# Graph network layer: edge messages, sums per node, normalised node update

A Trainium2 kernel in raw Bass, and a series of changes to it. Each change is traced through the code, then its result is given.

The kernel runs a software pipeline over 49 edge steps of 512 edges and 49 node steps of 1024 nodes; in `WHOLE` mode the node steps trail the edge steps by `NODE_LAG`, and the middle iterations form a hardware loop. GpSimd gathers the two end rows of each edge. VectorE takes the normalisation statistics, ScalarE normalises, applies the activations and copies PSUM out, and TensorE does the transposes and products. SyncE and ScalarE queue the loads and stores, and SBUF buffers rotate in rings of two or four. Everything between engines is ordered by counting semaphores, with most waits' counts computed from the step number; the PSUM tensors `ps_t`, `ps_hid`, `ps_upd`, `ps_e` and `ps_f` are shared by several stages.

## The inputs

The reference program's inputs, by name, type and shape:

~~~text
x: float32 [50000, 128]
src: int32 [25000]
dst: int32 [25000]
edge_attr_32: float32 [25000, 32]
node_vec: float32 [50000]
L0_gnn_mW1: float32 [290, 128]
L0_gnn_mb1: float32 [128]
L0_gnn_mW2: float32 [128, 128]
L0_gnn_mb2: float32 [128]
L0_gnn_uW1: float32 [257, 128]
L0_gnn_ub1: float32 [128]
L0_gnn_uW2: float32 [128, 128]
L0_gnn_ub2: float32 [128]
L0_gnn_ln_gamma: float32 [128]
L0_gnn_ln_beta: float32 [128]
~~~

## The kernel

This version passes the check below. Parts that the changes do not touch are left out, as marked.

~~~python
from contextlib import ExitStack
from itertools import count
import concourse.bass as bass
from concourse import mybir
P = 128
H = 128
EDGE_DIM = 32
NODES = 50000
EDGES = 25000
EPS = 1e-5
E_TILES = 4
E_STEP = E_TILES * P
EDGE_STEPS = -(-EDGES // E_STEP)
EDGES_PAD = EDGE_STEPS * E_STEP
EDGE_PAIRS = -(-EDGE_STEPS // 2)
EDGE_COLS = EDGES_PAD // P
N_TILES = 8
N_STEP = N_TILES * P
NODE_STEPS = -(-NODES // N_STEP)
NODES_PAD = NODE_STEPS * N_STEP
NODE_BLOCKS = NODE_STEPS * N_TILES
ROW = H + 1
FEAT = EDGE_DIM + 2
COORDS = 2 * E_TILES
MSG_ROW = H + 1
WINDOW = 112
SEARCH = 256
PER_LANE = 4
LANES = NODE_BLOCKS // PER_LANE
LANE_EDGES = PER_LANE * E_STEP // N_TILES
SEEN = LANE_EDGES + 2 * SEARCH
MSG_ROWS = EDGES_PAD + P
NO_NODE = NODES_PAD + N_STEP
TABLE_STEPS = -(-(NO_NODE + 1 + P) // N_STEP)
TABLE_ROWS = TABLE_STEPS * N_STEP
DUMMY = TABLE_ROWS - P
RING = 4
EARLY_TILES = 3
NODE_LAG = 4
BEFORE_FLAG = 1
MAGIC = 0x5F3759DF
ROOT_SCALE, ROOT_A, ROOT_B = 0.7233932484367724, (-3.0692141, 2.756387), (-0.65370209, 0.8934843)
C_IDENT, C_LOWER = 0, P
C_BOUND = 2 * P
C_SEARCH = C_BOUND + PER_LANE + 1
C_BASE = C_SEARCH + PER_LANE + 1
C_DUMMY = C_BASE + NODE_BLOCKS
C_COLS = C_DUMMY + 1
WHOLE, EDGES_ONLY, NODES_ONLY = "whole", "edges", "nodes"
def wait(eng, semaphore, count):
    if isinstance(count, int) and count <= 0:
        return
    eng.wait_ge(semaphore, count)
def wait_apart(eng, semaphore, count, passed):
    if isinstance(count, int) and count <= 0:
        return
    eng.wait_ge(semaphore, count)
    eng.sem_inc(passed, 1)
class Step:
    def __init__(self, n, phase, quarter):
        self.n = n
        self.slot = phase % RING
        self.fills4 = quarter + phase // RING
        self.half = phase % 2
        self.fills2 = 2 * quarter + phase // 2
    def pair(self):
        return self.fills2
class Iteration:
    def __init__(self, mode, phase, quarter):
        self.mode = mode
        self.phase, self.quarter = phase, quarter
        self.n = RING * quarter + phase
        self.edges, self.nodes = mode != NODES_ONLY, mode != EDGES_ONLY
        self.lag = NODE_LAG if mode == WHOLE else RING
    def _step(self, shift, steps, present):
        n = self.n + shift
        if not present or (isinstance(n, int) and not 0 <= n < steps):
            return None
        return Step(n, self.phase + shift, self.quarter)
    def edge(self, shift):
        return self._step(shift, EDGE_STEPS, self.edges)
    def node(self, shift):
        return self._step(shift - self.lag, NODE_STEPS, self.nodes)
    def edges_upto(self, shift):
        if not self.edges:
            return EDGE_STEPS
        n = self.n + shift + 1
        return min(max(n, 0), EDGE_STEPS) if isinstance(n, int) else n
    def nodes_upto(self, shift):
        if not self.nodes:
            return 0
        n = self.n - self.lag + shift + 1
        return min(max(n, 0), NODE_STEPS) if isinstance(n, int) else n
    def begins_nodes(self):
        return isinstance(self.n, int) and self.n == (BEFORE_FLAG if self.mode == WHOLE else 0)
    def stats_before(self):
        return self.n + (EDGE_STEPS - 1 if self.mode == NODES_ONLY else 0)
PIPELINES = {WHOLE: (11, 47, NODE_STEPS + NODE_LAG + 2),
             EDGES_ONLY: (8, 44, EDGE_STEPS + 3),
             NODES_ONLY: (8, 48, NODE_STEPS + RING + 2)}
def run_pipeline(eng, mode, body, begin=0):
    first, last, total = PIPELINES[mode]
    for n in range(begin, first):
        body(Iteration(mode, n % RING, n // RING))
    with eng.Fori(first // RING, last // RING) as quarter:
        for phase in range(first % RING, first % RING + RING):
            body(Iteration(mode, phase, quarter))
    for n in range(last, total):
        body(Iteration(mode, n % RING, n // RING))
def gnn_layer(nc, rows, x_steps, ends, dst_all, dst_seen, attr, node_vec, mW1, mb1, mW2, mb2, uW1, ub1, uW2, ub2,
              gamma, beta, consts, iota_row, out):
    f32, bf16, i32 = mybir.dt.float32, mybir.dt.bfloat16, mybir.dt.int32
    ALU, ACT, AX = mybir.AluOpType, mybir.ActivationFunctionType, mybir.AxisListType
# ... lines 114 to 118 left out
    msgs = nc.dram_tensor("msgs", (MSG_ROWS, MSG_ROW), f32, kind="Internal").ap()
    msgs_v = msgs[0:EDGES_PAD, :].rearrange("(s p t) f -> s p t f", p=P, t=E_TILES)
    first_dram = nc.dram_tensor("first_dram", (LANES, PER_LANE), i32, kind="Internal").ap()
    table = nc.dram_tensor("table", (TABLE_ROWS, H), f32, kind="Internal").ap()
# ... lines 123 to 125 left out
    with ctx:
        def sb(name, shape, dt=f32):
            return ctx.enter_context(nc.sbuf_tensor(name, shape, dt))
        def pb(name, shape, dt=f32):
            return ctx.enter_context(nc.psum_tensor(name, shape, dt))
        def sem(name):
            return ctx.enter_context(nc.semaphore(name))
        const = sb("const_sb", [P, C_COLS])
        ident, lower = const[:, C_IDENT:C_IDENT + P], const[:, C_LOWER:C_LOWER + P]
        bound = const[0:LANES, C_BOUND:C_BOUND + PER_LANE + 1]
        search_from = const[0:LANES, C_SEARCH:C_SEARCH + PER_LANE + 1]
        dummy_row = const[:, C_DUMMY:C_DUMMY + 1]
        w_src, w_dst, w_feat = sb("w_src", [P, H]), sb("w_dst", [P, H]), sb("w_feat", [P, H])
        w_node, w_agg, w_msg, w_msg_t = sb("w_node", [P, H]), sb("w_agg", [P, H]), sb("w_msg", [P, H]), sb("w_msg_t", [P, H])
        w_fold, w_out = sb("w_fold", [P, H]), sb("w_out", [P, H])
        mb1_col, ub1_col, mb2_col = (sb(n, [P, 1]) for n in ("mb1_col", "ub1_col", "mb2_col"))
        spare = sb("spare", [P, 1])
        mb2_cols, fold_bias = sb("mb2_cols", [P, P]), sb("fold_bias", [P, 1, H])
        bias_rest = [sb(f"bias_rest{b}", [P, 1, H]) for b in range(2)]
# ... lines 145 to 154 left out
        first_edge = sb("first_edge", [1, NODE_BLOCKS], i32)
        end_idx = [sb(f"end_idx{b}", [P, 2, E_TILES, 2], i32) for b in range(RING // 2)]
        ends_in = [sb(f"ends_in{b}", [P, 2, E_TILES, ROW]) for b in range(RING)]
        ends_norm = [sb(f"ends_norm{b}", [P, 2 * E_TILES, H]) for b in range(2)]
        ends_t = sb("ends_t", [P, 2 * E_STEP])
        coords = [sb(f"coords{b}", [COORDS, P]) for b in range(RING)]
        feat_t = [sb(f"feat_t{b}", [P, 2, E_STEP]) for b in range(RING // 2)]
        hidden_e = sb("hidden_e", [P, E_STEP])
        msg = [sb(f"msg{b}", [P, E_TILES, MSG_ROW]) for b in range(RING)]
        x_in = [sb(f"x_in{b}", [P, N_TILES, H]) for b in range(RING)]
        x_beta = [sb(f"x_beta{b}", [P, N_TILES, H]) for b in range(RING)]
        x_norm = [sb(f"x_norm{b}", [P, N_TILES, H]) for b in range(2)]
        h_t = [sb(f"h_t{b}", [P, N_STEP]) for b in range(2)]
# ... lines 168 to 173 left out
        NS = 3 * N_TILES
# ... lines 175 to 187 left out
        ps_upd = pb("ps_upd", [P, N_STEP])
        ps_e = pb("ps_e", [P, E_STEP])
        ps_f = pb("ps_f", [P, E_STEP])
        sp_passed, pool_passed = sem("sp_passed"), sem("pool_passed")
        seen_loaded, consts_loaded, fold_loaded = sem("seen_loaded"), sem("consts_loaded"), sem("fold_loaded")
        weights_loaded, late_loaded, coord_rows_loaded = sem("weights_loaded"), sem("late_loaded"), sem("coord_rows_loaded")
        zeros_made, tail_cleared, feat_cleared = sem("zeros_made"), sem("tail_cleared"), sem("feat_cleared")
        search_ops, first_ready = sem("search_ops"), sem("first_ready")
        worst_ready, worst_turned = sem("worst_ready"), sem("worst_turned")
        first_stored, first_loaded, flag_known = sem("first_stored"), sem("first_loaded"), sem("flag_known")
        biases_spread, weights_multiplied, weights_copied = sem("biases_spread"), sem("weights_multiplied"), sem("weights_copied")
        node_bias_ready = sem("node_bias_ready")
        edge_loaded = [sem(f"edge_loaded{b}") for b in range(RING // 2)]
# ... lines 201 to 228 left out
        def load_flag(eng):
            eng.wait_ge(flag_known, 1)
            return eng.value_load(sorted_near[0:1, 0:1], min_val=0, max_val=1)
        N_FOLD, N_WEIGHTS, N_LATE = 6, 5, 2
# ... lines 233 to 246 left out
        def _(sp):
            names = count()
            def load_edges(s):
                b = s.slot
                for past in (b, b + 1):
                    wait_apart(sp, gathered[past], s.fills4 * 32 * E_TILES, sp_passed)
                wait_apart(sp, dst_copied, s.n - RING + 2, sp_passed)
                sp.dma_start(end_idx[b // 2][:, :, :, :].rearrange("p s t c -> p (s t c)"), ends_v[s.pair()]).then_inc(edge_loaded[b // 2], 16)
            def load_attr(s):
                b = s.slot
                wait_apart(sp, hidden_e_summed, s.n - RING + 2, sp_passed)
                if isinstance(s.n, int) and s.n == 0:
                    sp.wait_ge(feat_cleared, 1 + RING // 2)
                sp.dma_start(feat_t[b // 2][0:EDGE_DIM, :, :].rearrange("f s e -> f (s e)"), attr_v[s.pair()]).then_inc(attr_loaded[b // 2], 16)
            def move_coords(s):
                b = s.slot
                wait_apart(sp, coords_copied, s.n + 1, sp_passed)
                wait_apart(sp, hidden_e_summed, s.n - RING + 1, sp_passed)
                for side in range(2):
                    sp.dma_start(feat_t[b // 2][EDGE_DIM + side:EDGE_DIM + side + 1, b % 2, :].rearrange("o (t p) -> o t p", p=P),
                                 coords[b][side * E_TILES:(side + 1) * E_TILES, :]).then_inc(coords_moved[b], 16)
            def load_nodes(k):
                b = k.slot
                wait_apart(sp, x_norm_ready, k.n - RING + 1, sp_passed)
                wait_apart(sp, x_beta_ready, k.n - RING + 1, sp_passed)
                sp.dma_start(x_in[b][:, :, :], x_v[k.n]).then_inc(x_loaded[b], 16)
            def store_last(k):
                wait_apart(sp, out_ready, k.n + 1, sp_passed)
                tail = slice(N_TILES // 2, N_TILES)
                sp.dma_start(out_v[k.n][:, tail, :], y_out[k.half][:, tail, :]).then_inc(stored[k.half], 16)
            def body(it):
                soon, k, done, e, own = it.node(1), it.node(0), it.node(-2), it.edge(-2), it.edge(-1)
                def load_ahead():
                    if further := it.node(5):
                        if it.begins_nodes():
                            for n in range(further.n):
                                load_nodes(Step(n, n, 0))
                        load_nodes(further)
                def load_pairs():
                    if (s := it.edge(2)) and s.slot % 2 == 0:
                        load_edges(s)
                    if (s := it.edge(0)) and s.slot % 2 == 0:
                        load_attr(s)
                def store_messages():
                    if not e:
                        return
                    wait_apart(sp, dst_copied, e.n + 1, sp_passed)
                    wait_apart(sp, msg_ready, e.n + 1, sp_passed)
                    sp.dma_start(msgs_v[e.n], msg[e.slot][:, :, :]).then_inc(msg_stored[e.slot], 16)
                def load_row():
                    if not soon:
                        return
                    wait_apart(sp, hidden_n_summed, 2 * soon.n - 2, sp_passed)
                    sp.dma_start(match[soon.half][WINDOW:WINDOW + 1, :, :], coord_v[soon.n]).then_inc(coord_loaded[soon.half], 16)
                def find_windows():
                    if not soon or it.mode != WHOLE:
                        return None
                    if isinstance(soon.n, int) and soon.n == 0:
                        sp.wait_ge(first_loaded, 16)
                        sp.wait_ge(tail_cleared, 16)
                        sp.wait_ge(msg_stored[0], 16)
                    regs = [sp.alloc_register(f"first{next(names)}") for j in range(N_TILES)]
                    sp.load(regs, first_edge[0:1, bass.ds(N_TILES * soon.n, N_TILES)])
                    return [sp.snap(r, donate=True, min_val=0, max_val=EDGES_PAD) for r in regs]
# ... lines 311 to 343 left out
            def scatter():
                sp.wait_ge(first_loaded, 16)
                sp.wait_ge(tail_cleared, 16)
                for b in range(RING):
                    sp.wait_ge(msg_stored[b], 16 * len(range(b, EDGE_STEPS, RING)))
                with sp.Fori(0, TABLE_STEPS) as s:
                    sp.dma_start(table_clear[s], zeros[:, :, :]).then_inc(table_cleared, 16)
                with sp.Fori(0, EDGE_COLS) as i:
                    sp.wait_ge(lone_scattered, 16 * i)
                    sp.dma_start(lone_msg[:, :], msgs[bass.ds(P * i, P), :]).then_inc(lone_loaded, 16)
                    sp.dma_start(lone_own[:, :], dst_all.rearrange("(i p o) -> i p o", p=P, o=1)[i]).then_inc(lone_loaded, 16)
                    sp.dma_start(lone_dst[:, :], dst_all.rearrange("(i p) -> i p", p=P)[bass.ds(i, 1), :].broadcast_to([P, P])).then_inc(lone_loaded, 16)
# ... lines 356 to 373 left out
        def _(pool):
            nc.gpsimd.memset(zeros[:, :, :], 0.0).then_inc(zeros_made, 1)
            def gather(s, t, side, dst):
                nc.gpsimd.indirect_dma_start(
                    out=dst, out_offset=None, in_=rows,
                    in_offset=bass.IndirectOffsetOnAxis(ap=end_idx[s.slot // 2][:, s.slot % 2, t, side:side + 1], axis=0),
                ).then_inc(gathered[s.slot], 16)
            def body(it):
                new = it.edge(0)
                if new:
                    wait_apart(pool, edge_loaded[new.slot // 2], (new.fills4 + 1) * 16, pool_passed)
                    wait_apart(pool, ends_norm_ready, new.n - RING + 1, pool_passed)
                    wait_apart(pool, coords_turned, new.n - RING + 1, pool_passed)
                    for t in range(E_TILES):
                        gather(new, t, 0, ends_in[new.slot][:, 0, t, :])
                        gather(new, t, 1, ends_in[new.slot][:, 1, t, :])
            def scatter():
                pool.wait_ge(table_cleared, 16 * TABLE_STEPS)
                with pool.Fori(0, EDGE_COLS) as i:
                    wait_apart(pool, lone_row_ready, i + 1, pool_passed)
                    wait_apart(pool, lone_sums_ready, i + 1, pool_passed)
                    nc.gpsimd.indirect_dma_start(
                        out=table, out_offset=bass.IndirectOffsetOnAxis(ap=lone_row[:, 0:1], axis=0),
                        in_=lone_sums[:, :], in_offset=None, compute_op=ALU.add,
                    ).then_inc(lone_scattered, 16)
            run_steps(pool, body, scatter)
        @block.tensor
        def _(pe):
            def cols(t):
                return slice(t * P, (t + 1) * P)
            pe.wait_ge(consts_loaded, 16)
            pe.wait_ge(worst_ready, 1)
            nc.tensor.transpose(ps_t[0:1, E_STEP:E_STEP + P], worst[:, :], ident).then_inc(worst_turned, 1)
            pe.wait_ge(fold_loaded, 16 * N_FOLD)
            nc.tensor.transpose(ps_t[:, 0:P], w_msg[:, :], ident).then_inc(weights_multiplied, 1)
            pe.wait_ge(biases_spread, 1)
            nc.tensor.matmul(ps_hid[:, E_STEP:E_STEP + P], mb2_cols[:, :], w_agg[:, :], start=True, stop=True)
            nc.tensor.matmul(ps_upd[:, 0:P], w_node[:, :], b2_cols[:, :], start=True, stop=True)
            pe.wait_ge(weights_copied, 1)
            nc.tensor.matmul(ps_hid[:, 0:P], w_msg_t[:, :], w_agg[:, :], start=True, stop=True).then_inc(weights_multiplied, 1)
            pe.wait_ge(weights_copied, 2)
            pe.wait_ge(node_bias_ready, 1)
            pe.wait_ge(weights_loaded, 16 * N_WEIGHTS)
            def keep_busy(products):
                for _ in range(products):
                    nc.tensor.matmul(ps_upd[:, 0:E_STEP], ident, const[:, 0:E_STEP], start=True, stop=True)
            keep_busy(2)
            def body(it):
                near, k, own, e = it.node(1), it.node(0), it.edge(-1), it.edge(-2)
                def begin_messages():
                    if not e:
                        return
                    pe.wait_ge(ends_copied, e.n + 1)
                    wait(pe, msg_ready, e.n)
                    nc.tensor.matmul(ps_e[:, :], w_src[:, :], ends_t[:, 0:E_STEP], start=True, stop=False)
                    nc.tensor.matmul(ps_e[:, :], w_dst[:, :], ends_t[:, E_STEP:], start=False, stop=False)
                    pe.wait_ge(attr_loaded[e.slot // 2], (e.fills4 + 1) * 16)
                    pe.wait_ge(coords_moved[e.slot], (e.fills4 + 1) * 32)
                    nc.tensor.matmul(ps_e[:, :], w_feat[:, :], feat_t[e.slot // 2][:, e.slot % 2, :], start=False, stop=True).then_inc(hidden_e_summed, 1)
                def turn_coords():
                    if not own:
                        return
                    pe.wait_ge(gathered[own.slot], (own.fills4 + 1) * 32 * E_TILES)
                    wait(pe, coords_copied, own.n)
                    nc.tensor.transpose(ps_f[0:COORDS, 0:P], ends_in[own.slot][:, :, :, H].rearrange("p s t -> p (s t)"), ident).then_inc(coords_turned, 1)
                def turn_nodes(edges_copied):
                    if not near:
                        return
                    pe.wait_ge(x_norm_ready, near.n + 1)
                    wait(pe, x_copied, near.n)
                    wait(pe, ends_copied, edges_copied)
                    for j in range(N_TILES):
                        last = nc.tensor.transpose(ps_t[:, cols(j)], x_norm[near.half][:, j, :], ident)
                    last.then_inc(x_transposed, 1)
                def end_messages():
                    if not e:
                        return
                    pe.wait_ge(hidden_e_ready, e.n + 1)
                    if isinstance(e.n, int) and e.n == 0:
                        pe.wait_ge(bias_split, 1)
                    nc.tensor.matmul(ps_e[:, :], ones_bf[:, :], bias_rows[:, :, :].rearrange("p t h -> p (t h)"), start=True, stop=False)
                    for t in range(E_TILES):
                        last = nc.tensor.matmul(ps_e[:, cols(t)], hidden_e[:, cols(t)], w_fold[:, :], start=False, stop=t == E_TILES - 1)
                    last.then_inc(msg_summed, 1)
                def turn_ends(nodes_copied):
                    if not own:
                        return
                    pe.wait_ge(ends_norm_ready, own.n + 1)
                    wait(pe, ends_copied, own.n)
                    wait(pe, x_copied, nodes_copied)
                    for t in range(2 * E_TILES):
                        last = nc.tensor.transpose(ps_t[:, cols(t)], ends_norm[own.half][:, t, :], ident)
                    last.then_inc(ends_transposed, 1)
                if not k:
                    begin_messages()
                    turn_coords()
                    end_messages()
                    early = it.mode != NODES_ONLY and isinstance(it.n, int) and BEFORE_FLAG <= it.n < NODE_LAG
                    if early:
                        keep_busy((5, 2, 4)[it.n - BEFORE_FLAG])
                    turn_ends(it.nodes_upto(0))
                    if early:
                        keep_busy(1)
                    turn_nodes(it.edges_upto(-1))
                    return
                begin_messages()
                turn_coords()
                turn_nodes(it.edges_upto(-2))
                end_messages()
                pe.wait_ge(x_copied, k.n + 1)
                pe.wait_ge(coord_loaded[k.half], 16 * (k.fills2 + 1))
                if isinstance(k.n, int) and k.n == 0:
# ... lines 486 to 488 left out
                for half in range(2):
                    tiles = range(half * E_TILES, (half + 1) * E_TILES)
                    bank = slice(half * E_STEP, (half + 1) * E_STEP)
                    wait(pe, hidden_n_ready, 2 * k.n - 1 + half)
                    nc.tensor.matmul(ps_hid[:, bank], w_node[:, :], h_t[k.half][:, bank], start=True, stop=False)
                    pe.wait_ge(match_ready, 2 * k.n + 1 + half)
# ... lines 495 to 512 left out
            def scatter():
                with pe.Fori(0, EDGE_COLS) as i:
                    pe.wait_ge(lone_equal_ready, i + 1)
                    pe.wait_ge(lone_sums_ready, i)
                    nc.tensor.matmul(ps_f[:, 0:P], lone_equal[:, :], lone_msg[:, 0:H], start=True, stop=True).then_inc(lone_summed, 1)
            run_steps(pe, body, scatter)
        @block.scalar
        def _(act):
            for dst, source in (
                    (w_msg[:, :], mW2), (w_agg[:, :], uW1[H:2 * H, :]), (w_node[:, :], uW1[0:H, :]),
                    (mb2_col[:, :], mb2.rearrange("(p o) -> p o", o=1)),
                    (b2_col[:, :], ub2.rearrange("(p o) -> p o", o=1)),
                    (ub1_col[:, :], ub1.rearrange("(p o) -> p o", o=1))):
                act.dma_start(dst, source).then_inc(fold_loaded, 16)
            for dst, source in (
                    (w_src[:, :], mW1[0:H, :]), (w_dst[:, :], mW1[H:2 * H, :]),
                    (w_feat[0:FEAT, :], mW1[2 * H:2 * H + FEAT, :]),
                    (mb1_col[:, :], mb1.rearrange("(p o) -> p o", o=1)), (w_out[:, :], uW2)):
                if source.shape[0] == FEAT:
                    act.wait_ge(feat_cleared, 1)
                act.dma_start(dst, source).then_inc(weights_loaded, 16)
            for b in range(2):
                act.dma_start(msg_in[b][WINDOW:WINDOW + 1, :, 0:H],
                              uW1[2 * H:2 * H + 1, :].rearrange("(o j) n -> o j n", j=1).broadcast_to([1, N_TILES, H])).then_inc(coord_rows_loaded, 16)
            act.wait_ge(fold_loaded, 16 * N_FOLD)
            nc.scalar.activation(spare[:, :], mb2_col[:, :], ACT.Silu)
            act.wait_ge(weights_multiplied, 1)
            nc.scalar.activation(w_msg_t[:, :], ps_t[:, 0:P], ACT.Copy).then_inc(weights_copied, 1)
            act.wait_ge(weights_multiplied, 2)
            nc.scalar.activation(w_fold[:, :], ps_hid[:, 0:P], ACT.Copy)
            nc.scalar.activation(fold_bias[:, 0, :], ps_hid[:, E_STEP:E_STEP + P], ACT.Copy).then_inc(weights_copied, 1)
            act.wait_ge(node_bias_ready, 1)
            act.wait_ge(weights_loaded, 16 * N_WEIGHTS)
            def body(it):
# ... lines 547 to 549 left out
                def load_nodes():
                    if not further:
                        return
                    act.wait_ge(x_norm_ready, further.n - RING + 1)
                    act.wait_ge(x_beta_ready, further.n - RING + 1)
                    act.dma_start(x_in[further.slot][:, :, :], x_v[further.n]).then_inc(x_loaded[further.slot], 16)
                def store_nodes():
                    if not done:
                        return
                    act.wait_ge(out_ready, done.n + 1)
                    act.dma_start(out_v[done.n], y_out[done.half][:, :, :]).then_inc(stored[done.half], 16)
                def norm(dst, source, c, function=ACT.Identity):
                    return nc.scalar.activation(dst, source, function, bias=minus[was][:, c:c + 1], scale=rstd[was][:, c:c + 1])
                def activate_edges():
                    if not e:
                        return
                    act.wait_ge(hidden_e_summed, e.n + 1)
                    wait(act, msg_summed, e.n)
                    nc.scalar.activation(hidden_e[:, :], ps_e[:, :], ACT.Silu, bias=mb1_col[:, :]).then_inc(hidden_e_ready, 1)
                def copy_coords():
                    if not own:
                        return
                    act.wait_ge(coords_turned, own.n + 1)
                    wait(act, hidden_e_summed, own.n - RING + 1)
                    nc.scalar.activation(coords[own.slot][:, :], ps_f[0:COORDS, 0:P], ACT.Copy).then_inc(coords_copied, 1)
                def copy_nodes():
                    if not near:
                        return
                    act.wait_ge(x_transposed, near.n + 1)
                    wait(act, update_summed, 2 * near.n - 2)
                    nc.scalar.activation(h_t[near.half][:, :], ps_t[:, :], ACT.Identity, bias=b2_col[:, :]).then_inc(x_copied, 1)
                def evict_messages():
                    if not e:
                        return
                    act.wait_ge(msg_summed, e.n + 1)
                    wait(act, msg_stored[e.slot], 16 * e.fills4)
                    nc.scalar.activation(msg[e.slot][:, :, 0:H], ps_e[:, :].rearrange("p (t h) -> p t h", t=E_TILES), ACT.Copy).then_inc(msg_ready, 1)
                def norm_ends(tiles):
                    if not own:
                        return
                    if tiles.start == 0:
                        begin_ends()
                    for c in tiles:
                        last = norm(ends_norm[own.half][:, c, :], ends_in[own.slot][:, c // E_TILES, c % E_TILES, 0:H], c)
                    if tiles.stop == 2 * E_TILES:
                        last.then_inc(ends_norm_ready, 1)
                def begin_ends():
                    act.wait_ge(edge_loaded[own.slot // 2], (own.fills4 + 1) * 16)
                    wait(act, msg_stored[own.slot], 16 * own.fills4)
                    nc.scalar.activation(msg[own.slot][:, :, H:H + 1], end_idx[own.slot // 2][:, own.slot % 2, :, 1:2], ACT.Copy).then_inc(dst_copied, 1)
                    act.wait_ge(rstd_ready, 2 * it.stats_before())
                    act.wait_ge(gathered[own.slot], (own.fills4 + 1) * 32 * E_TILES)
                    wait(act, ends_transposed, own.n - 1)
                def copy_ends():
                    if not own:
                        return
                    act.wait_ge(ends_transposed, own.n + 1)
                    wait(act, hidden_e_summed, own.n)
                    nc.scalar.activation(ends_t[:, :], ps_t[:, :], ACT.Relu).then_inc(ends_copied, 1)
                def norm_nodes():
                    if not later:
                        return
                    act.wait_ge(rstd_ready, 2 * it.stats_before())
                    act.wait_ge(x_loaded[later.slot], 16 * (later.fills4 + 1))
                    wait(act, x_transposed, later.n - 1)
                    for j in range(N_TILES):
                        last = norm(x_norm[later.half][:, j, :], x_in[later.slot][:, j, :], 2 * E_TILES + j, ACT.Relu)
                    last.then_inc(x_norm_ready, 1)
                if not k:
                    activate_edges()
                    copy_coords()
                    if e and isinstance(e.n, int) and e.n == 0:
                        norm_ends(range(2 * E_TILES))
                        evict_messages()
                    else:
                        evict_messages()
                        norm_ends(range(2 * E_TILES))
                    copy_ends()
                    copy_nodes()
                    norm_nodes()
                    if it.node(-1):
                        store_nodes()
                    return
                norm_ends(range(EARLY_TILES))
                activate_edges()
                copy_coords()
                copy_nodes()
                evict_messages()
                norm_ends(range(EARLY_TILES, 2 * E_TILES))
                for half in range(2):
                    bank = slice(half * E_STEP, (half + 1) * E_STEP)
                    act.wait_ge(hidden_n_summed, 2 * k.n + 1 + half)
                    wait(act, update_summed, 2 * k.n - 1 + half)
                    nc.scalar.activation(hidden_n[:, bank], ps_hid[:, bank], ACT.Silu, bias=node_bias[:, :]).then_inc(hidden_n_ready, 1)
                    if half == 0:
                        store_nodes()
# ... lines 646 to 649 left out
        STAT_OPS = 7
        MEAN, SQUARES = 1, 2
        BIAS_AT = 32
        HALF = N_TILES // 2
        X_AT = 2 * E_TILES
        Y_AT = X_AT + N_TILES
        @block.vector
        def _(dve):
            V = nc.vector
            V.memset(w_feat[:, :], 0.0).then_inc(feat_cleared, 1)
            V.memset(worst[:, :], -1.0)
            V.memset(ones[:, 0:SEARCH], 1.0)
            V.memset(ones[:, SEARCH:], 1.0).then_inc(search_ops, 1)
            for b in range(RING // 2):
                V.memset(feat_t[b][:, :, :], 0.0).then_inc(feat_cleared, 1)
            dve.wait_ge(seen_loaded, 16)
            dve.wait_ge(consts_loaded, 16)
            dve.wait_ge(search_ops, 1)
            for g in range(PER_LANE + 1):
                at = g * (LANE_EDGES // PER_LANE)
                last = V.scalar_tensor_tensor(is_below[:, g, :], seen[:, at:at + 2 * SEARCH], bound[:, g:g + 1], ones[:, :],
# ... lines 671 to 673 left out
            dve.wait_ge(search_ops, 2)
            V.tensor_tensor(first_f[:, :], below[:, :], search_from, ALU.add).then_inc(search_ops, 1)
            V.tensor_reduce(wrong[:, 0:1], step_down[:, :], AX.X, ALU.max)
            V.tensor_reduce(wrong[:, 1:2], below[:, :], AX.X, ALU.max)
# ... lines 678 to 681 left out
            V.tensor_scalar(limits[:, 1:2], wrong[:, 1:2], -float(2 * SEARCH - 1), None, ALU.add)
            V.tensor_scalar(wrong[:, 2:3], limits[:, 0:1], -1.0, 1.0, ALU.mult, ALU.add).then_inc(search_ops, 1)
            dve.wait_ge(search_ops, 5)
            V.tensor_copy(wrong[:, 1:2], limits[:, 1:2])
# ... lines 686 to 719 left out
            def body(it):
# ... lines 721 to 724 left out
                def pair_stats(into, c, tiles):
                    return V.bn_stats(into[:, c:c + 2, :].rearrange("p c s -> p (c s)"), tiles.rearrange("p t f -> p f t"))
# ... lines 727 to 738 left out
                def match_nodes(half):
# ... lines 740 to 748 left out
                    V.scalar_tensor_tensor(match[k.half][0:WINDOW, tiles, :], iota[0:WINDOW, tiles, :],
                                           const[0:WINDOW, bass.ds(C_BASE + N_TILES * k.n, 1)],
                                           msg_in[k.half][0:WINDOW, tiles, H:H + 1].broadcast_to([WINDOW, HALF, P]),
                                           ALU.add, ALU.is_equal).then_inc(match_ready, 1)
                def finish(j):
                    if not done:
                        return
                    if j == 0:
                        dve.wait_ge(centred_ready, 2 * done.n + 2)
                        dve.wait_ge(rstd_ready, 2 * it.stats_before())
                        dve.wait_ge(x_beta_ready, done.n + 1)
                        wait(dve, stored[done.half], 16 * done.fills2)
                    last = V.scalar_tensor_tensor(y_out[done.half][:, j, :], centred[:, j, :], rstd[was][:, Y_AT + j:Y_AT + j + 1],
                                                  x_beta[done.slot][:, j, :], ALU.mult, ALU.add)
                    if j == HALF - 1 and isinstance(done.n, int) and done.n == NODE_STEPS - 1:
                        last.then_inc(half_out, 1)
                    if j == N_TILES - 1:
                        last.then_inc(out_ready, 1)
                def add_beta(half):
                    if not later:
                        return
                    if half == 0:
                        if k:
                            dve.wait_ge(x_loaded[later.slot], 16 * (later.fills4 + 1))
                        wait(dve, out_ready, later.n - RING + 1)
                        if isinstance(later.n, int) and later.n == 0:
                            dve.wait_ge(late_loaded, 16 * N_LATE)
                    tiles = slice(half * HALF, (half + 1) * HALF)
                    last = V.tensor_tensor(x_beta[later.slot][:, tiles, :], x_in[later.slot][:, tiles, :],
                                           beta_row[:, :, :].broadcast_to([P, HALF, H]), ALU.add)
                    if half == 1:
                        last.then_inc(x_beta_ready, 1)
                def x_stat(n, j, into):
                    if not n:
                        return
                    if j == 0:
                        dve.wait_ge(x_loaded[n.slot], 16 * (n.fills4 + 1))
                    last = pair_stats(into, X_AT + j, x_in[n.slot][:, j:j + 2, :])
                    if j == N_TILES - 2:
                        last.then_inc(x_stats, 1)
                def y_stat(j):
                    if not prev:
                        return
                    if j % HALF == 0:
                        dve.wait_ge(update_summed, 2 * prev.n + 1 + j // HALF)
                    last = pair_stats(own_stats, Y_AT + j, ps_upd[:, j * P:(j + 2) * P].rearrange("p (t f) -> p t f", f=H))
                    if j == N_TILES - 2:
                        last.then_inc(y_stats, 1)
                late = prev and not new and not ahead
                def between(j):
                    if late:
                        centre(j)
                        centre(j + 1)
                    elif k:
                        x_stat(ahead, j, next_stats)
# ... lines 804 to 816 left out
                    match_nodes(1)
                    for j in range(N_TILES):
                        centre(j)
                if nxt and it.begins_nodes():
                    for j in range(0, N_TILES, 2):
                        x_stat(nxt, j, own_stats)
                if new:
                    dve.wait_ge(gathered[new.slot], (new.fills4 + 1) * 32 * E_TILES)
                    for c in range(0, 2 * E_TILES, 2):
                        side, t = divmod(c, E_TILES)
                        last = pair_stats(own_stats, c, ends_in[new.slot][:, side, t:t + 2, 0:H])
                    last.then_inc(ends_stats, 1)
                if not (new or nxt or prev):
                    for j in range(0, N_TILES, 2):
                        x_stat(ahead, j, next_stats)
                    add_beta(0)
                    add_beta(1)
                    return
                base = it.stats_before() * STAT_OPS
                lo = 0 if new else X_AT if nxt else Y_AT
                hi = Y_AT + N_TILES if prev else Y_AT if nxt else X_AT
                at = slice(lo, hi)
                if new:
                    dve.wait_ge(ends_stats, new.n + 1)
                if nxt:
                    dve.wait_ge(x_stats, nxt.n + 1)
                wait(dve, rstd_ready, 2 * it.stats_before())
                if late:
                    dve.wait_ge(y_stats, prev.n + 1)
                V.tensor_scalar(var[:, at], own_stats[:, at, SQUARES], 1.0 / H, EPS, ALU.mult, ALU.add).then_inc(stat_ops, 1)
                between(0)
                dve.wait_ge(stat_ops, base + 1)
                V.tensor_scalar(guess[:, at].bitcast(i32), var[:, at].bitcast(i32), -0.5, MAGIC, ALU.mult, ALU.add).then_inc(stat_ops, 1)
                between(2)
                dve.wait_ge(stat_ops, base + 2)
# ... lines 852 to 855 left out
                between(6)
                dve.wait_ge(stat_ops, base + 4)
                V.scalar_tensor_tensor(root_p[:, at], root_e[:, at], ROOT_A[0], root_e[:, at], ALU.add, ALU.mult).then_inc(stat_ops, 1)
                V.scalar_tensor_tensor(root_q[:, at], root_e[:, at], ROOT_B[0], root_e[:, at], ALU.add, ALU.mult).then_inc(stat_ops, 1)
                dve.wait_ge(stat_ops, base + 5)
                V.scalar_tensor_tensor(root_r[:, at], root_p[:, at], ROOT_A[1], guess[:, at], ALU.add, ALU.mult).then_inc(stat_ops, 1)
                if k:
                    add_beta(0)
                dve.wait_ge(stat_ops, base + 7)
                wait(dve, ends_norm_ready, it.edges_upto(-RING))
                wait(dve, x_norm_ready, it.nodes_upto(-1))
                V.scalar_tensor_tensor(rstd[b][:, at], root_q[:, at], ROOT_B[1], root_r[:, at], ALU.add, ALU.mult).then_inc(rstd_ready, 1)
                if k:
                    add_beta(1)
                dve.wait_ge(rstd_ready, 2 * it.stats_before() + 1)
                V.scalar_tensor_tensor(minus[b][:, at], own_stats[:, at, MEAN], -1.0, rstd[b][:, at], ALU.mult, ALU.mult).then_inc(rstd_ready, 1)
                if not k:
                    add_beta(0)
                    add_beta(1)
                if not (k or late):
                    for j in range(0, N_TILES, 2):
                        x_stat(ahead, j, next_stats)
            def scatter():
                V.memset(msg_in[0][0:WINDOW, :, :], 0.0)
                V.memset(msg_in[1][0:WINDOW, :, :], 0.0).then_inc(no_messages, 1)
                with dve.Fori(0, EDGE_COLS) as i:
                    dve.wait_ge(lone_loaded, 48 * i + 48)
                    V.scalar_tensor_tensor(lone_equal[:, :], lone_dst[:, :], lone_own[:, 0:1], lower, ALU.is_equal, ALU.mult,
                                           accum_out=lone_upto[:, 0:1]).then_inc(lone_equal_ready, 1)
                    dve.wait_ge(lone_equal_ready, i + 1)
                    V.tensor_scalar(lone_repeats[:, :], lone_upto[:, :], -1.0, float(DUMMY + P), ALU.add, ALU.mult).then_inc(lone_repeats_ready, 1)
                    dve.wait_ge(lone_repeats_ready, i + 1)
                    V.scalar_tensor_tensor(lone_row[:, :], lone_repeats[:, :], dummy_row, lone_own[:, :], ALU.min, ALU.max).then_inc(lone_row_ready, 1)
                    dve.wait_ge(lone_summed, i + 1)
                    V.tensor_copy(lone_sums[:, :], ps_f[:, 0:P]).then_inc(lone_sums_ready, 1)
                dve.wait_ge(no_messages, 1)
            run_steps(dve, body, scatter, split_bias)
def kernel(x, src, dst, edge_attr_32, node_vec, L0_gnn_mW1, L0_gnn_mb1, L0_gnn_mW2, L0_gnn_mb2, L0_gnn_uW1,
# ... lines 894 to 934 left out
    args = [nc.dram_tensor(n, a.shape, mybir.dt.from_np(a.dtype), kind="ExternalInput").ap() for n, a in arrays.items()]
    out = nc.dram_tensor("out", (NODE_STEPS * P, N_TILES * H), mybir.dt.float32, kind="ExternalOutput").ap()
# ... lines 937 to 941 left out
~~~

## The check

Each version is built for the chip and then run in the instruction-level simulator with its race detector on. The run must end, and the outputs must be finite and agree with the reference within bounds. A version can fail by a data race (a PSUM bank conflict among them), a semaphore race, a deadlock, NaN or inf, wrong values, a read of memory that it has not written, or a refusal by the build. The simulator fills memory that was never written with NaN and refuses most reads of bytes that still belong to an earlier tile.

## Change 1, to the kernel above

~~~diff
--- before.py
+++ after.py
@@ -93,6 +93,8 @@
         return min(max(n, 0), NODE_STEPS) if isinstance(n, int) else n
     def begins_nodes(self):
         return isinstance(self.n, int) and self.n == (BEFORE_FLAG if self.mode == WHOLE else 0)
+    def turns_first(self):
+        return self.mode == WHOLE and isinstance(self.n, int) and self.n == NODE_LAG - 1
     def stats_before(self):
         return self.n + (EDGE_STEPS - 1 if self.mode == NODES_ONLY else 0)
 PIPELINES = {WHOLE: (11, 47, NODE_STEPS + NODE_LAG + 2),
@@ -255,8 +257,6 @@
             def load_attr(s):
                 b = s.slot
                 wait_apart(sp, hidden_e_summed, s.n - RING + 2, sp_passed)
-                if isinstance(s.n, int) and s.n == 0:
-                    sp.wait_ge(feat_cleared, 1 + RING // 2)
                 sp.dma_start(feat_t[b // 2][0:EDGE_DIM, :, :].rearrange("f s e -> f (s e)"), attr_v[s.pair()]).then_inc(attr_loaded[b // 2], 16)
             def move_coords(s):
                 b = s.slot
@@ -468,13 +468,16 @@
                     begin_messages()
                     turn_coords()
                     end_messages()
+                    if it.turns_first():
+                        turn_nodes(0)
                     early = it.mode != NODES_ONLY and isinstance(it.n, int) and BEFORE_FLAG <= it.n < NODE_LAG
                     if early:
-                        keep_busy((5, 2, 4)[it.n - BEFORE_FLAG])
+                        keep_busy((5, 2, 2)[it.n - BEFORE_FLAG])
                     turn_ends(it.nodes_upto(0))
                     if early:
                         keep_busy(1)
-                    turn_nodes(it.edges_upto(-1))
+                    if not it.turns_first():
+                        turn_nodes(it.edges_upto(-1))
                     return
                 begin_messages()
                 turn_coords()
@@ -577,7 +580,8 @@
                         return
                     act.wait_ge(x_transposed, near.n + 1)
                     wait(act, update_summed, 2 * near.n - 2)
-                    nc.scalar.activation(h_t[near.half][:, :], ps_t[:, :], ACT.Identity, bias=b2_col[:, :]).then_inc(x_copied, 1)
+                    turned = ps_upd if it.turns_first() else ps_t
+                    nc.scalar.activation(h_t[near.half][:, :], turned[:, :], ACT.Identity, bias=b2_col[:, :]).then_inc(x_copied, 1)
                 def evict_messages():
                     if not e:
                         return
@@ -624,18 +628,20 @@
                     else:
                         evict_messages()
                         norm_ends(range(2 * E_TILES))
+                    copy_nodes()
                     copy_ends()
-                    copy_nodes()
                     norm_nodes()
                     if it.node(-1):
                         store_nodes()
                     return
-                norm_ends(range(EARLY_TILES))
+                early = 0 if isinstance(k.n, int) and k.n == 0 else EARLY_TILES
+                if early:
+                    norm_ends(range(early))
                 activate_edges()
                 copy_coords()
                 copy_nodes()
                 evict_messages()
-                norm_ends(range(EARLY_TILES, 2 * E_TILES))
+                norm_ends(range(early, 2 * E_TILES))
                 for half in range(2):
                     bank = slice(half * E_STEP, (half + 1) * E_STEP)
                     act.wait_ge(hidden_n_summed, 2 * k.n + 1 + half)
@@ -820,6 +826,13 @@
                 if nxt and it.begins_nodes():
                     for j in range(0, N_TILES, 2):
                         x_stat(nxt, j, own_stats)
+                if not k:
+                    if ahead:
+                        wait(dve, rstd_ready, 2 * it.stats_before())
+                    for j in range(0, N_TILES, 2):
+                        x_stat(ahead, j, next_stats)
+                    add_beta(0)
+                    add_beta(1)
                 if new:
                     dve.wait_ge(gathered[new.slot], (new.fills4 + 1) * 32 * E_TILES)
                     for c in range(0, 2 * E_TILES, 2):
@@ -827,10 +840,6 @@
                         last = pair_stats(own_stats, c, ends_in[new.slot][:, side, t:t + 2, 0:H])
                     last.then_inc(ends_stats, 1)
                 if not (new or nxt or prev):
-                    for j in range(0, N_TILES, 2):
-                        x_stat(ahead, j, next_stats)
-                    add_beta(0)
-                    add_beta(1)
                     return
                 base = it.stats_before() * STAT_OPS
                 lo = 0 if new else X_AT if nxt else Y_AT
@@ -869,12 +878,6 @@
                     add_beta(1)
                 dve.wait_ge(rstd_ready, 2 * it.stats_before() + 1)
                 V.scalar_tensor_tensor(minus[b][:, at], own_stats[:, at, MEAN], -1.0, rstd[b][:, at], ALU.mult, ALU.mult).then_inc(rstd_ready, 1)
-                if not k:
-                    add_beta(0)
-                    add_beta(1)
-                if not (k or late):
-                    for j in range(0, N_TILES, 2):
-                        x_stat(ahead, j, next_stats)
             def scatter():
                 V.memset(msg_in[0][0:WINDOW, :, :], 0.0)
                 V.memset(msg_in[1][0:WINDOW, :, :], 0.0).then_inc(no_messages, 1)
~~~

The change removes `load_attr`'s wait on `feat_cleared`, calls `turn_nodes` before `turn_ends` in the iteration `turns_first` marks, makes `copy_nodes` read `ps_upd` there, and moves `x_stat`, `add_beta`, `copy_nodes` and `norm_ends` calls. Two things are to be checked: whether the DMA into `feat_t` is ordered after the memset of `feat_t`, and whether `turn_nodes` writes the PSUM tensor that `copy_nodes` reads in that iteration.

At step 0 `load_attr` calls `wait_apart(sp, hidden_e_summed, s.n - RING + 2, sp_passed)` with a count of -2, which returns at once. VectorE's memset of `feat_t` still raises `feat_cleared`, but the one printed wait left on it, ScalarE's for 1, covers `w_feat`. No printed line now holds the DMA into rows 0:32 behind that memset, so the printed lines alone do not show the two writes ordered. Both put defined bytes there, so no instruction lacks data because of it. The fault below stops an instruction as it executes.

`turns_first` holds at `n == 3`, where `near.n` is 0 and `k` is absent. `turn_nodes` still transposes into `ps_t[:, cols(j)]` and raises `x_transposed` to 1, which releases `copy_nodes`.

`copy_nodes` then reads `turned[:, :]` with `turned` being `ps_upd`, 1024 columns. TensorE has so far written `ps_upd[:, 0:P]` and, in `keep_busy`, `ps_upd[:, 0:E_STEP]`, columns 0 to 511. The path with `k` begins at iteration 4. ScalarE therefore reads columns 512 to 1023 of `ps_upd` unwritten.

Verdict: it reads memory that it has not written, or goes out of bounds.

Result: the version read memory that it had not written, or went out of bounds.

~~~text
RuntimeError: Attempt to read data for psum tensor ps_upd (id: 3) accessed memory that's partially uninitialized
~~~

## Change 2, to the kernel above

~~~diff
--- before.py
+++ after.py
@@ -93,6 +93,8 @@
         return min(max(n, 0), NODE_STEPS) if isinstance(n, int) else n
     def begins_nodes(self):
         return isinstance(self.n, int) and self.n == (BEFORE_FLAG if self.mode == WHOLE else 0)
+    def turns_first(self):
+        return self.mode == WHOLE and isinstance(self.n, int) and self.n == NODE_LAG - 1
     def stats_before(self):
         return self.n + (EDGE_STEPS - 1 if self.mode == NODES_ONLY else 0)
 PIPELINES = {WHOLE: (11, 47, NODE_STEPS + NODE_LAG + 2),
@@ -416,7 +418,7 @@
             pe.wait_ge(weights_loaded, 16 * N_WEIGHTS)
             def keep_busy(products):
                 for _ in range(products):
-                    nc.tensor.matmul(ps_upd[:, 0:E_STEP], ident, const[:, 0:E_STEP], start=True, stop=True)
+                    nc.tensor.matmul(ps_hid[:, 0:E_STEP], ident, const[:, 0:E_STEP], start=True, stop=True)
             keep_busy(2)
             def body(it):
                 near, k, own, e = it.node(1), it.node(0), it.edge(-1), it.edge(-2)
@@ -441,9 +443,11 @@
                         return
                     pe.wait_ge(x_norm_ready, near.n + 1)
                     wait(pe, x_copied, near.n)
-                    wait(pe, ends_copied, edges_copied)
+                    if not it.turns_first():
+                        wait(pe, ends_copied, edges_copied)
+                    turned = ps_upd if it.turns_first() else ps_t
                     for j in range(N_TILES):
-                        last = nc.tensor.transpose(ps_t[:, cols(j)], x_norm[near.half][:, j, :], ident)
+                        last = nc.tensor.transpose(turned[:, cols(j)], x_norm[near.half][:, j, :], ident)
                     last.then_inc(x_transposed, 1)
                 def end_messages():
                     if not e:
@@ -577,7 +581,8 @@
                         return
                     act.wait_ge(x_transposed, near.n + 1)
                     wait(act, update_summed, 2 * near.n - 2)
-                    nc.scalar.activation(h_t[near.half][:, :], ps_t[:, :], ACT.Identity, bias=b2_col[:, :]).then_inc(x_copied, 1)
+                    turned = ps_upd if it.turns_first() else ps_t
+                    nc.scalar.activation(h_t[near.half][:, :], turned[:, :], ACT.Identity, bias=b2_col[:, :]).then_inc(x_copied, 1)
                 def evict_messages():
                     if not e:
                         return
@@ -624,18 +629,20 @@
                     else:
                         evict_messages()
                         norm_ends(range(2 * E_TILES))
+                    copy_nodes()
                     copy_ends()
-                    copy_nodes()
                     norm_nodes()
                     if it.node(-1):
                         store_nodes()
                     return
-                norm_ends(range(EARLY_TILES))
+                early = 0 if isinstance(k.n, int) and k.n == 0 else EARLY_TILES
+                if early:
+                    norm_ends(range(early))
                 activate_edges()
                 copy_coords()
                 copy_nodes()
                 evict_messages()
-                norm_ends(range(EARLY_TILES, 2 * E_TILES))
+                norm_ends(range(early, 2 * E_TILES))
                 for half in range(2):
                     bank = slice(half * E_STEP, (half + 1) * E_STEP)
                     act.wait_ge(hidden_n_summed, 2 * k.n + 1 + half)
@@ -820,6 +827,13 @@
                 if nxt and it.begins_nodes():
                     for j in range(0, N_TILES, 2):
                         x_stat(nxt, j, own_stats)
+                if not k:
+                    if ahead:
+                        wait(dve, rstd_ready, 2 * it.stats_before())
+                    for j in range(0, N_TILES, 2):
+                        x_stat(ahead, j, next_stats)
+                    add_beta(0)
+                    add_beta(1)
                 if new:
                     dve.wait_ge(gathered[new.slot], (new.fills4 + 1) * 32 * E_TILES)
                     for c in range(0, 2 * E_TILES, 2):
@@ -827,10 +841,6 @@
                         last = pair_stats(own_stats, c, ends_in[new.slot][:, side, t:t + 2, 0:H])
                     last.then_inc(ends_stats, 1)
                 if not (new or nxt or prev):
-                    for j in range(0, N_TILES, 2):
-                        x_stat(ahead, j, next_stats)
-                    add_beta(0)
-                    add_beta(1)
                     return
                 base = it.stats_before() * STAT_OPS
                 lo = 0 if new else X_AT if nxt else Y_AT
@@ -869,12 +879,6 @@
                     add_beta(1)
                 dve.wait_ge(rstd_ready, 2 * it.stats_before() + 1)
                 V.scalar_tensor_tensor(minus[b][:, at], own_stats[:, at, MEAN], -1.0, rstd[b][:, at], ALU.mult, ALU.mult).then_inc(rstd_ready, 1)
-                if not k:
-                    add_beta(0)
-                    add_beta(1)
-                if not (k or late):
-                    for j in range(0, N_TILES, 2):
-                        x_stat(ahead, j, next_stats)
             def scatter():
                 V.memset(msg_in[0][0:WINDOW, :, :], 0.0)
                 V.memset(msg_in[1][0:WINDOW, :, :], 0.0).then_inc(no_messages, 1)
~~~

The change sends the first node transposes through `ps_upd`, dropping their wait on `ends_copied`, points `keep_busy` at `ps_hid`, and reorders `copy_nodes`, `norm_ends`, `x_stat` and `add_beta`. Two things are to be checked: whether every earlier read of `ps_hid` and `ps_upd` is complete before its new writer starts, and whether `copy_nodes` ahead of `copy_ends` leaves no circular wait between ScalarE and TensorE.

ScalarE's set-up reads of `ps_hid` fill `w_fold` and `fold_bias`; the second raises `weights_copied` to 2, and the Trainium skill's PSUM page calls that queue strict FIFO. TensorE passes `pe.wait_ge(weights_copied, 2)` and `pe.wait_ge(node_bias_ready, 1)` before any `keep_busy`, whose last calls are in iteration 3; ScalarE's `hidden_n` reads begin with `k` in iteration 4. The transposes into `ps_upd` follow the same waits, as `keep_busy` into it did before the change. Iteration 4 passes `pe.wait_ge(x_copied, k.n + 1)`, raised by `copy_nodes`, before its node products.

In iteration 3 `turn_ends` needs `ends_norm_ready` 3, which ScalarE raises ahead of `copy_nodes`, and `ends_copied` 2, raised in iteration 2. `turn_nodes` then needs `x_norm_ready` 1, as it did before the change, and no `ends_copied`. So `x_transposed` reaches 1, `copy_nodes` passes, and `copy_ends` finds `ends_transposed` at 3. No circle exists there. In iteration 4 ScalarE starts `norm_ends` later, but `ends_norm_ready` still rises at the same place in its body.

On VectorE, the earlier `x_stat` into `next_stats` stands behind `wait(dve, rstd_ready, 2 * it.stats_before())`, two increments per earlier iteration, which includes the `minus` operation that last read that buffer.

Verdict: it passes the check.

Result: the version passed the check.

## Change 3, to the kernel above

~~~diff
--- before.py
+++ after.py
@@ -135,7 +135,7 @@
         bound = const[0:LANES, C_BOUND:C_BOUND + PER_LANE + 1]
         search_from = const[0:LANES, C_SEARCH:C_SEARCH + PER_LANE + 1]
         dummy_row = const[:, C_DUMMY:C_DUMMY + 1]
-        w_src, w_dst, w_feat = sb("w_src", [P, H]), sb("w_dst", [P, H]), sb("w_feat", [P, H])
+        w_src, w_dst, w_feat = sb("w_src", [P, H]), sb("w_dst", [P, H]), sb("w_feat", [FEAT, H])
         w_node, w_agg, w_msg, w_msg_t = sb("w_node", [P, H]), sb("w_agg", [P, H]), sb("w_msg", [P, H]), sb("w_msg_t", [P, H])
         w_fold, w_out = sb("w_fold", [P, H]), sb("w_out", [P, H])
         mb1_col, ub1_col, mb2_col = (sb(n, [P, 1]) for n in ("mb1_col", "ub1_col", "mb2_col"))
@@ -158,7 +158,7 @@
         ends_norm = [sb(f"ends_norm{b}", [P, 2 * E_TILES, H]) for b in range(2)]
         ends_t = sb("ends_t", [P, 2 * E_STEP])
         coords = [sb(f"coords{b}", [COORDS, P]) for b in range(RING)]
-        feat_t = [sb(f"feat_t{b}", [P, 2, E_STEP]) for b in range(RING // 2)]
+        feat_t = [sb(f"feat_t{b}", [FEAT, 2, E_STEP]) for b in range(RING // 2)]
         hidden_e = sb("hidden_e", [P, E_STEP])
         msg = [sb(f"msg{b}", [P, E_TILES, MSG_ROW]) for b in range(RING)]
         x_in = [sb(f"x_in{b}", [P, N_TILES, H]) for b in range(RING)]
@@ -255,8 +255,6 @@
             def load_attr(s):
                 b = s.slot
                 wait_apart(sp, hidden_e_summed, s.n - RING + 2, sp_passed)
-                if isinstance(s.n, int) and s.n == 0:
-                    sp.wait_ge(feat_cleared, 1 + RING // 2)
                 sp.dma_start(feat_t[b // 2][0:EDGE_DIM, :, :].rearrange("f s e -> f (s e)"), attr_v[s.pair()]).then_inc(attr_loaded[b // 2], 16)
             def move_coords(s):
                 b = s.slot
@@ -526,10 +524,8 @@
                 act.dma_start(dst, source).then_inc(fold_loaded, 16)
             for dst, source in (
                     (w_src[:, :], mW1[0:H, :]), (w_dst[:, :], mW1[H:2 * H, :]),
-                    (w_feat[0:FEAT, :], mW1[2 * H:2 * H + FEAT, :]),
+                    (w_feat[:, :], mW1[2 * H:2 * H + FEAT, :]),
                     (mb1_col[:, :], mb1.rearrange("(p o) -> p o", o=1)), (w_out[:, :], uW2)):
-                if source.shape[0] == FEAT:
-                    act.wait_ge(feat_cleared, 1)
                 act.dma_start(dst, source).then_inc(weights_loaded, 16)
             for b in range(2):
                 act.dma_start(msg_in[b][WINDOW:WINDOW + 1, :, 0:H],
@@ -656,12 +652,9 @@
         @block.vector
         def _(dve):
             V = nc.vector
-            V.memset(w_feat[:, :], 0.0).then_inc(feat_cleared, 1)
             V.memset(worst[:, :], -1.0)
             V.memset(ones[:, 0:SEARCH], 1.0)
             V.memset(ones[:, SEARCH:], 1.0).then_inc(search_ops, 1)
-            for b in range(RING // 2):
-                V.memset(feat_t[b][:, :, :], 0.0).then_inc(feat_cleared, 1)
             dve.wait_ge(seen_loaded, 16)
             dve.wait_ge(consts_loaded, 16)
             dve.wait_ge(search_ops, 1)
@@ -764,20 +757,16 @@
                         last.then_inc(half_out, 1)
                     if j == N_TILES - 1:
                         last.then_inc(out_ready, 1)
-                def add_beta(half):
+                def add_beta():
                     if not later:
                         return
-                    if half == 0:
-                        if k:
-                            dve.wait_ge(x_loaded[later.slot], 16 * (later.fills4 + 1))
-                        wait(dve, out_ready, later.n - RING + 1)
-                        if isinstance(later.n, int) and later.n == 0:
-                            dve.wait_ge(late_loaded, 16 * N_LATE)
-                    tiles = slice(half * HALF, (half + 1) * HALF)
-                    last = V.tensor_tensor(x_beta[later.slot][:, tiles, :], x_in[later.slot][:, tiles, :],
-                                           beta_row[:, :, :].broadcast_to([P, HALF, H]), ALU.add)
-                    if half == 1:
-                        last.then_inc(x_beta_ready, 1)
+                    if k:
+                        dve.wait_ge(x_loaded[later.slot], 16 * (later.fills4 + 1))
+                    wait(dve, out_ready, later.n - RING + 1)
+                    if isinstance(later.n, int) and later.n == 0:
+                        dve.wait_ge(late_loaded, 16 * N_LATE)
+                    V.tensor_tensor(x_beta[later.slot][:, :, :], x_in[later.slot][:, :, :],
+                                    beta_row[:, :, :].broadcast_to([P, N_TILES, H]), ALU.add).then_inc(x_beta_ready, 1)
                 def x_stat(n, j, into):
                     if not n:
                         return
@@ -829,8 +818,7 @@
                 if not (new or nxt or prev):
                     for j in range(0, N_TILES, 2):
                         x_stat(ahead, j, next_stats)
-                    add_beta(0)
-                    add_beta(1)
+                    add_beta()
                     return
                 base = it.stats_before() * STAT_OPS
                 lo = 0 if new else X_AT if nxt else Y_AT
@@ -859,19 +847,16 @@
                 V.scalar_tensor_tensor(root_q[:, at], root_e[:, at], ROOT_B[0], root_e[:, at], ALU.add, ALU.mult).then_inc(stat_ops, 1)
                 dve.wait_ge(stat_ops, base + 5)
                 V.scalar_tensor_tensor(root_r[:, at], root_p[:, at], ROOT_A[1], guess[:, at], ALU.add, ALU.mult).then_inc(stat_ops, 1)
-                if k:
-                    add_beta(0)
+                if not k:
+                    add_beta()
                 dve.wait_ge(stat_ops, base + 7)
                 wait(dve, ends_norm_ready, it.edges_upto(-RING))
                 wait(dve, x_norm_ready, it.nodes_upto(-1))
                 V.scalar_tensor_tensor(rstd[b][:, at], root_q[:, at], ROOT_B[1], root_r[:, at], ALU.add, ALU.mult).then_inc(rstd_ready, 1)
-                if k:
-                    add_beta(1)
                 dve.wait_ge(rstd_ready, 2 * it.stats_before() + 1)
                 V.scalar_tensor_tensor(minus[b][:, at], own_stats[:, at, MEAN], -1.0, rstd[b][:, at], ALU.mult, ALU.mult).then_inc(rstd_ready, 1)
-                if not k:
-                    add_beta(0)
-                    add_beta(1)
+                if k:
+                    add_beta()
                 if not (k or late):
                     for j in range(0, N_TILES, 2):
                         x_stat(ahead, j, next_stats)
~~~

The change cuts `w_feat` and `feat_t` to `FEAT` partitions, drops their memsets and the `feat_cleared` waits, and merges the two `add_beta` halves into one call at a new place. Two things are to be checked: whether DMAs write every partition of `w_feat` and `feat_t` before the matmul reads it, and whether `add_beta` still runs after `x_in` is loaded and increments `x_beta_ready` once per step.

`w_feat` has 34 partitions, and `(w_feat[:, :], mW1[2 * H:2 * H + FEAT, :])` loads all 34 as one of five DMAs behind `pe.wait_ge(weights_loaded, 16 * N_WEIGHTS)`. In `feat_t`, `load_attr` writes rows 0:32 for both steps of a pair, and `move_coords` writes rows 32 and 33, 4 × 128 = 512 columns each. TensorE waits for `attr_loaded` at `(e.fills4 + 1) * 16` and `coords_moved` at `(e.fills4 + 1) * 32`, two DMAs of 16. Every row that the matmul contracts is written, and both waits on `feat_cleared` go together with its increments.

`add_beta` has three call sites: the early return, `if not k` and `if k`. An iteration takes one of them, so `x_beta_ready` rises once per step. With `k` the call itself waits on `x_loaded`. Without `k` it moves from behind `minus` to behind `root_r`; no wait between those places is on `x_loaded`, so the `x_stat` waits it relied on still precede it. Its single `tensor_tensor` reads all of `x_in` before the increment that `load_nodes` awaits.

Verdict: it passes the check.

Result: the version passed the check.

## Change 4, on top of change 2

~~~diff
--- before.py
+++ after.py
@@ -472,13 +472,16 @@
                     begin_messages()
                     turn_coords()
                     end_messages()
+                    if it.turns_first():
+                        turn_nodes(0)
                     early = it.mode != NODES_ONLY and isinstance(it.n, int) and BEFORE_FLAG <= it.n < NODE_LAG
                     if early:
-                        keep_busy((5, 2, 4)[it.n - BEFORE_FLAG])
+                        keep_busy((5, 2, 2)[it.n - BEFORE_FLAG])
                     turn_ends(it.nodes_upto(0))
                     if early:
                         keep_busy(1)
-                    turn_nodes(it.edges_upto(-1))
+                    if not it.turns_first():
+                        turn_nodes(it.edges_upto(-1))
                     return
                 begin_messages()
                 turn_coords()
~~~

The change calls `turn_nodes` before `turn_ends`, with argument 0, in the iteration that `turns_first` marks, and shortens that iteration's `keep_busy` from four products to two. Two things are to be checked: whether `x_norm_ready` can reach its count without TensorE work that now comes after `turn_nodes`, and whether nothing overwrites the transposes in `ps_upd` before `copy_nodes` has read them.

In iteration 3 `near.n` is 0, so `turn_nodes` waits for `x_norm_ready` at 1 and for `x_copied` at 0, which returns at once. ScalarE raises `x_norm_ready` in `norm_nodes`, which stands behind `copy_nodes` in its body. `copy_nodes` for step 0, in iteration 3, consumes transposes of that result, so step 0 is normalised in iteration 2 or earlier. ScalarE's waits on TensorE in iterations 0 to 2 reach `hidden_e_summed` 1, `msg_summed` 1, `coords_turned` 2 and `ends_transposed` 2. TensorE raises all of these in iterations 0 to 2, ahead of the new call, so none depends on the later `turn_ends`.

After `turn_nodes` has filled `ps_upd`, iteration 3 issues `keep_busy(2)` and `keep_busy(1)` into `ps_hid`, and `turn_ends` into `ps_t`. In iteration 4 `turns_first` is false, so `turn_nodes` uses `ps_t`; `begin_messages` and `end_messages` use `ps_e`, and `turn_coords` uses `ps_f`. `pe.wait_ge(x_copied, k.n + 1)` then holds the node products until `copy_nodes` has raised `x_copied` to 1. The transposes stay in place until read.

Verdict: it passes the check.

Result: the version passed the check.

## Change 5, on top of change 4

~~~diff
--- before.py
+++ after.py
@@ -666,12 +666,9 @@
         @block.vector
         def _(dve):
             V = nc.vector
-            V.memset(w_feat[:, :], 0.0).then_inc(feat_cleared, 1)
             V.memset(worst[:, :], -1.0)
             V.memset(ones[:, 0:SEARCH], 1.0)
             V.memset(ones[:, SEARCH:], 1.0).then_inc(search_ops, 1)
-            for b in range(RING // 2):
-                V.memset(feat_t[b][:, :, :], 0.0).then_inc(feat_cleared, 1)
             dve.wait_ge(seen_loaded, 16)
             dve.wait_ge(consts_loaded, 16)
             dve.wait_ge(search_ops, 1)
~~~

The change removes the VectorE memsets of `w_feat` and of the `feat_t` buffers, together with their increments of `feat_cleared`. Two things are to be checked: whether every partition of `w_feat` and `feat_t` that the matmul into `ps_e` reads has been written, and whether each remaining wait on `feat_cleared` has increments enough to reach its count.

`w_feat` and the `feat_t` buffers keep 128 partitions. DMAs write `w_feat[0:FEAT, :]`, 34 rows, and in `feat_t` rows 0:32 from `load_attr` and rows 32 and 33 from `move_coords`. The matmul takes `w_feat[:, :]` and all of `feat_t`'s partitions, so rows 34 to 127 of both would be read unwritten. TensorE does not get that far, because the waits below stop it in set-up.

The deleted memsets were the only increments of `feat_cleared`, which stays 0. ScalarE issues the loads of `w_src` and `w_dst`, then stops at `act.wait_ge(feat_cleared, 1)`. Its copy into `w_msg_t`, further down the same queue, would raise `weights_copied`. TensorE therefore stays at `pe.wait_ge(weights_copied, 1)`, and the matmul that would bring `weights_multiplied` to 2 is never issued.

SyncE stops in `load_attr` for step 0 at `sp.wait_ge(feat_cleared, 1 + RING // 2)`, which asks for 3. `load_edges` for step 4 comes behind it, so GpSimd never sees `edge_loaded[0]` at 32. No instruction is left that could raise `feat_cleared`.

Verdict: it deadlocks.

Result: the version deadlocked.

~~~text
DeadlockException: Deadlock detected!
simulate(): machine quiescent with 10 timeline(s) still parked — deadlock:
  The program has branches, so an instruction said to be still to come may never run.
  Core 0: ACT is stuck at I-5457 (DMACopy, kernel.py:540): feat_cleared (Sem110) is 0 and must be >= 1. Nothing found on this core adds to it.
  Core 0: SP is stuck at I-66 (DMACopy, kernel.py:262): feat_cleared (Sem110) is 0 and must be >= 3. Nothing found on this core adds to it.
  Core 0: PL is stuck at I-1867 (EventSemaphore, just after kernel.py:379): edge_loaded0 (Sem122) is 16 and must be >= 32. SP I-97 (DMACopy, kernel.py:256) would add 16, but comes 18 instructions after I-66, where SP is stuck; 7 more instructions would add to it.
[cut]
~~~
